# A change to a kernel

A Trainium2 kernel in raw Bass. Each change is traced through the code before it is run; then its result is given, and at the end why.

## The inputs

From the reference program:

~~~python
kernel_name = 'mk_conv_seq_d2_conv_nchw512_r2_a267be'
~~~

The reference program's inputs, by name, type and shape:

~~~text
x: float32 [8, 256, 32, 32]
L0_conv_gamma: float32 [256]
L0_conv_beta: float32 [256]
L0_conv_w_qkv: float32 [768, 256]
L0_conv_b_qkv: float32 [768]
L0_conv_w_proj: float32 [256, 256]
L0_conv_b_proj: float32 [256]
L1_conv_gn_w: float32 [256]
L1_conv_gn_b: float32 [256]
L1_conv_qkv_w: float32 [768, 256]
L1_conv_proj_w: float32 [256, 256]
L1_conv_proj_b: float32 [256]
~~~

## The kernel

This version passes the check below. Parts that the changes do not touch are left out, as marked.

~~~python
from contextlib import ExitStack
import numpy as np
import concourse.bass as bass
from concourse import mybir
F32 = mybir.dt.float32
F32R = mybir.dt.float32r
ALU = mybir.AluOpType
ACT = mybir.ActivationFunctionType
AX = mybir.AxisListType
LAYERS, B, C, S = 2, 8, 256, 1024
HEADS, GROUPS = 8, 32
EPS = 1e-5
HD = C // HEADS
SCALE = float(HD) ** -0.5
P = 128
CT = C // P
HG = HEADS // CT
NT = S // P
HALF = 512
NH = S // HALF
BLOCKS = LAYERS * B
SLOTS = BLOCKS * CT
UNITS = NH * NT * HG
KROWS = 3 * HD
MROW = KROWS
POOLED = 7
POOLED_END = (6, 6, 4)
QUARTERS = 2 * NH
STAGE_DMAS = 2 * 3
ROW_DMAS = 16 * (NT // NH)
RING = 3
TILES = 6
MAX_GROUP = HG * NH
LEAD = 8
AHEAD = NT * HG + LEAD
LATER = 1
PV_AT = 3
PV_TILES = 2
DENSE_AT = (6, 9)
SUMS_AT = 19
SUMS_AT_END = 11
ROWS_AT = 7
START_PARTS = (0, 2, 1, 3)
V_AT, QK_AT = (1, 3, 5, 7), (1, 3)
V_OUT_AFTER, LOW_AFTER = (3, 5), (7, 11, 15, 19)
BUSY = 3, 12
STATS_AT = (37, 39, 42, 44)
GN_AT = 6
NORMALISE_AT = (13, 17, 25, 29)
LOOP_FROM, LOOP_SLOTS = 1, 4
LOOPS = (SLOTS - 4) // LOOP_SLOTS
HALVES = NH * SLOTS
END = HALVES - len(POOLED_END)
def pooled_in(half):
    return POOLED if half < END else POOLED_END[half - END]
def added(half, k):
    return sum(pooled_in(h) - 1 for h in range(half)) + k
def summed_at(half):
    hf = half % NH
    return half // NH + hf, (SUMS_AT if half < END else SUMS_AT_END) + (1 - hf) * UNITS // NH
class Slot:
    def __init__(self, n, j, phase):
        self.n, self.j = n, j
        self.g = phase % 2
        self.qk = phase % 2
        self.v = (phase // 2) % 2
        self.phase = phase
def plain(n):
    return Slot(n, n // 2, n % 4)
def looped(i, k):
    return Slot(LOOP_SLOTS * i + LOOP_FROM + k, 2 * i + (LOOP_FROM + k) // 2, (LOOP_FROM + k) % 4)
def write_slots(slot):
    for n in range(SLOTS):
        slot(plain(n), first=n == 0, has_next=n + 1 < SLOTS, has_second=n + 2 < SLOTS, has_third=n + 3 < SLOTS)
def max_unit_at(n, u):
    w = AHEAD + u
    return (n, w) if w < UNITS else (n + 1, w - UNITS)
def row_at(slot_n, u):
    e = (AHEAD + u) // MAX_GROUP
    return NT * slot_n + e
def max_ring():
    order = [("max", w) for w in range(AHEAD)]
    for n in range(SLOTS):
        for u in range(UNITS):
            w = UNITS * n + AHEAD + u
            if w < UNITS * SLOTS:
                order.append(("max", w))
            order += [("sums", half) for half in range(max(0, NH * n - 1), NH * n + NH) if summed_at(half) == (n, u)]
    order.append(("sums", HALVES - 1))
    return order
MAX_RING = max_ring()
MAX_PLACE = {use: place for place, use in enumerate(MAX_RING)}
def maxima_to(w):
    return w + 1 - AHEAD
def rows_to(row):
    return row + 1 - AHEAD // MAX_GROUP
def dense_at(u, later=0):
    v = u - later - DENSE_AT[0]
    step, part = divmod(v, 2 * HG)
    if part not in (0, DENSE_AT[1] - DENSE_AT[0]):
        return None, None
    return step, int(part > 0)
def attention_layers(nc, x, w_qkv, w_proj, pars, bias_v, bias_proj, group_in, out):
    nc.disable_value_cache = True
    ctx = ExitStack()
    with ctx:
        def sb(name, shape, dt=F32):
            return ctx.enter_context(nc.sbuf_tensor(name, shape, dt))
        def bank(name):
            return ctx.enter_context(nc.psum_tensor(name, [P, HALF], F32))
        def sem(name):
            return ctx.enter_context(nc.semaphore(name))
        between = nc.dram_tensor("between", [B, CT, P, S], F32).ap()
        wq = sb("wq", [P, CT, 3 * C])
        wp = sb("wp", [P, CT, C])
        bv = sb("bv", [P, HALF])
        par = sb("par", [P, 2, 8])
# ... lines 118 to 134 left out
        stage = {w: sb("stage_" + w, [P, S], F32R) for w in ("qh", "ql", "kh", "kl")}
        qs = [sb(f"qs{b}", [P, HG, S], F32R) for b in range(2)]
        ks = [sb(f"ks{b}", [P, HG, S], F32R) for b in range(2)]
        v = [sb(f"v{b}", [P, NT, C]) for b in range(2)]
        pt = [sb(f"pt{b}", [P, HG, HALF]) for b in range(TILES)]
# ... lines 140 to 147 left out
        ps_s = ctx.enter_context(nc.psum_tensor("ps_s", [P, 2 * RING * HALF], F32))
        def score_bank(b):
            return ps_s[:, b * HALF:(b + 1) * HALF]
        ps_m = [score_bank(b) for b in range(RING)]
        ps_t = [score_bank(b) for b in (4, 5, 3)]
        ps_v = bank("ps_v")
        ps_d = bank("ps_d")
        loaded = sem("constants_loaded")
        weights = sem("weights_loaded")
        wproj_loaded = sem("wproj_loaded")
        x_loaded = sem("x_loaded")
        res_loaded = sem("res_loaded")
        stored = sem("stored")
        staged = [sem(f"staged_head{h}") for h in range(HG)]
        constants_set = sem("constants_set")
        ones_row_set = sem("ones_row_set")
        bn_done = sem("bn_done")
        mv_done = sem("mv_done")
        mv_summed = sem("mv_summed")
        gm_ready = sem("gm_ready")
        gm_done = sem("gm_done")
        gn_step = sem("gn_step")
        xn_done = sem("xn_done")
        qk_ready = sem("qk_ready")
        qkh_done = sem("qkh_done")
        qkl_done = sem("qkl_done")
        v_ready = sem("v_ready")
        v_done = sem("v_done")
        proj_ready = sem("proj_ready")
        proj_done = sem("proj_done")
        sm_ready = sem("sm_ready")
        max_done = sem("max_done")
        wide_done = sem("wide_done")
        neg_done = sem("neg_done")
        row_loaded = [sem(f"row_loaded_head{h}") for h in range(HG)]
        st_ready = sem("st_ready")
        exp_done = sem("exp_done")
        pv_done = sem("pv_done")
        pool_added = sem("pool_added")
        last_tile_added = sem("last_tile_added")
        sum_ready = sem("sum_ready")
        raw_done = sem("raw_done")
        divide_step = sem("divide_step")
        norm_done = sem("norm_done")
        start_banks = [ps_d] + ps_m
        last_bank = ps_m[(MAX_PLACE["sums", HALVES - 1] + 1) % RING]
        def tile_of(half, t):
            return pt[(NT * half + t) % TILES]
        block = ctx.enter_context(nc.Block())
        @block.sync
        def _(sp):
            def load_block(layer, src, image, parity):
                for ct in range(CT):
                    sp.dma_start(xn[parity][:, ct, :], src[image, ct]).then_inc(x_loaded, 16)
                sp.dma_start(par[:, parity, :], pars[layer]).then_inc(x_loaded, 16)
            def load_weights(layer):
                sp.dma_start(wq[:, :, :], w_qkv[layer]).then_inc(weights, 16)
                sp.dma_start(bv[:, :], bias_v[layer]).then_inc(weights, 16)
            def load_residual(layer, src, image):
                for ct in range(CT):
                    sp.dma_start(res[:, NH * ct:NH * ct + NH, :],
                                 src[image, ct].rearrange("p (h s) -> p h s", h=NH)).then_inc(res_loaded, 16)
                sp.dma_start(bp[:, :], bias_proj[layer]).then_inc(res_loaded, 16)
            def store_piece(dst, j, image, piece):
                sp.wait_ge(proj_done, CT * NH * j + piece + 1)
                h, ct = piece // CT, piece % CT
                sp.dma_start(dst[image, ct][:, h * HALF:(h + 1) * HALF],
                             res[:, NH * ct + h, :]).then_inc(stored, 16)
            def stage_head(n, b, h):
                if h == 0:
                    sp.wait_ge(qkl_done, 4 * n + 4)
                for dst, parts in ((ks[b], ("kh", "kl", "kh")), (qs[b], ("qh", "qh", "ql"))):
                    for r, part in enumerate(parts):
                        sp.dma_start(dst[HD * r:HD * (r + 1), h, :].bitcast(F32),
                                     stage[part][HD * h:HD * (h + 1), :].bitcast(F32)).then_inc(staged[h], 16)
            def load_row(row, b, e):
                hf, h = e // HG, e % HG
                if row < AHEAD // MAX_GROUP:
                    sp.wait_ge(wide_done, NT // NH * (row + 1))
                else:
                    sp.wait_ge(neg_done, rows_to(row))
                for t in range(NT // NH):
                    c = hf * HALF + t * P
                    sp.dma_start(qs[b][MROW:MROW + 1, h, c:c + P].bitcast(F32), neg_max[:, h, t:t + 1].bitcast(F32),
                                 allow_slow_non_contiguous=True).then_inc(row_loaded[h], 16)
            def slot_row(s, u, has_next=True):
                e = row_at(0, u)
                if e < NT:
                    load_row(row_at(s.n, u), s.qk, e)
                elif has_next:
                    load_row(row_at(s.n, u), 1 - s.qk, e - NT)
# ... lines 239 to 244 left out
            def stage_queries(h):
                for r, part in enumerate(("qh", "qh", "ql")):
                    sp.dma_start(qs[0][HD * r:HD * (r + 1), h, :].bitcast(F32),
                                 stage[part][HD * h:HD * (h + 1), :].bitcast(F32)).then_inc(staged[h], 16)
            def stage_keys(h, rows):
                for r in rows:
                    part = ("kh", "kl", "kh")[r]
                    sp.dma_start(ks[0][HD * r:HD * (r + 1), h, :].bitcast(F32),
                                 stage[part][HD * h:HD * (h + 1), :].bitcast(F32)).then_inc(staged[h], 16)
            sp.wait_ge(qkl_done, NH)
            stage_queries(0)
            sp.wait_ge(qkl_done, 2 * NH)
            stage_keys(0, (0, 1))
            stage_queries(1)
# ... lines 259 to 263 left out
            def slot(s, next_layer=None, dsrc=None, ddst=None, done_layer=None, has_next=True):
                if has_next and not (isinstance(s.n, int) and s.n == 0):
                    sp.wait_ge(st_ready, UNITS * s.n)
                for u in range(0, UNITS, MAX_GROUP):
                    if has_next and u < HG * MAX_GROUP:
                        stage_head(s.n + 1, 1 - s.qk, u // MAX_GROUP)
                    slot_row(s, u + ROWS_AT, has_next)
                    piece = u // MAX_GROUP
                    if s.g == 1 and piece == LOAD_AT and next_layer is not None:
                        sp.wait_ge(qkl_done, 4 * (2 * s.j + 2))
                        load_block(next_layer, x if next_layer == 0 else between, s.j + 2 - B * next_layer, s.v)
                    if s.g == 1 and piece == RESIDUAL_AT:
                        if not (isinstance(s.j, int) and s.j == 0):
                            sp.wait_ge(stored, 16 * CT * NH * s.j)
                        load_residual(done_layer, dsrc, s.j - B * done_layer)
                    if s.g == 0 and ddst is not None and piece < CT * NH:
                        store_piece(ddst, s.j - 1, s.j - 1 - B * done_layer, piece)
            def body(i, next_layer, done_layer):
                dsrc, ddst = (x, between) if done_layer == 0 else (between, out)
                for k in range(LOOP_SLOTS):
                    s = looped(i, k)
                    if isinstance(i, int) and s.n == 2 * B - 2:
                        sp.wait_ge(qk_ready, 4 * 2 * B)
                        sp.wait_ge(v_done, 4 * B)
                        load_weights(1)
                    slot(s, next_layer, dsrc, ddst, done_layer)
                    if isinstance(i, int) and s.g == 0 and s.j == B:
                        sp.dma_start(wp[:, :, :], w_proj[1]).then_inc(wproj_loaded, 16)
# ... lines 292 to 305 left out
        def _(pe):
            def scores_t(s, u, has_third):
                hf, t, h = u // (NT * HG), u // HG % NT, u % HG
                if UNITS * s.n + u >= RING:
                    pe.wait_ge(exp_done, UNITS * s.n + u - RING + 1)
                else:
                    pe.wait_ge(wide_done, AHEAD // 2 - (0 if u == 2 else 2))
                if t == 0:
                    pe.wait_ge(row_loaded[h], ROW_DMAS * (NH * s.n + hf + 1))
                pe.matmul(ps_t[(UNITS * s.n + u) % RING][:, :], ks[s.qk][0:KROWS + 1, h, t * P:(t + 1) * P],
                          qs[s.qk][0:KROWS + 1, h, hf * HALF:(hf + 1) * HALF],
                          start=True, stop=True).then_inc(st_ready, 1)
            def max_bank_free(place):
                if place >= RING:
                    kind, number = MAX_RING[place - RING]
                    if kind == "max" and number < AHEAD:
                        pe.wait_ge(wide_done, number // 2 + 1)
                    elif kind == "max":
                        pe.wait_ge(max_done, maxima_to(number))
                    else:
                        pe.wait_ge(norm_done, number + 1)
            def scores_for_max(slot_n, slot_qk, u):
                n, w = max_unit_at(slot_n, u)
                b = slot_qk if w >= AHEAD else 1 - slot_qk
                hf, h, t, kf = w // (NT * HG), w // MAX_GROUP % HG, w // NH % (NT // NH), w % NH
                if w % MAX_GROUP == 0 and hf == 0:
                    pe.wait_ge(staged[h], 16 * STAGE_DMAS * (n + 1))
                place = MAX_PLACE["max", UNITS * n + w]
                max_bank_free(place)
                c = hf * HALF + t * P
                pe.matmul(ps_m[place % RING][:, :], qs[b][0:KROWS, h, c:c + P],
                          ks[b][0:KROWS, h, kf * HALF:(kf + 1) * HALF],
                          start=True, stop=True).then_inc(sm_ready, 1)
            def weighted_values(s, hf, t):
                half = NH * s.n + hf
                pe.wait_ge(exp_done, HG * (NT * half + t + 1))
                if t == 0:
                    if isinstance(half, int) and half == 0:
                        pe.wait_ge(qkl_done, 4 + 3)
                    else:
                        pe.wait_ge(raw_done, half)
                    if hf == 0:
                        pe.wait_ge(v_done, 4 * s.j + 4)
                        if s.g == 0 and 0 < s.n < SLOTS - 2:
                            pe.wait_ge(gm_done, s.j + 2)
                for h in range(HG):
                    c = (s.g * HG + h) * HD
                    mm = pe.matmul(ps_v[HD * h:HD * (h + 1), :], v[s.v][:, t, c:c + HD],
                                   tile_of(half, t)[:, h, :], start=(t == 0), stop=(t == NT - 1))
                mm.then_inc(pv_done, 1)
            def sums(half, tiles, first=True, last=True):
# ... lines 357 to 370 left out
                if last:
                    mm.then_inc(sum_ready, 1)
            def project_qk(g, parity, r, kt, bank=ps_d):
                which, hf = r // NH, r % NH
                c = which * C + g * P
                mm = pe.matmul(bank[:, :], wq[:, kt, c:c + P], xn[parity][:, kt, hf * HALF:(hf + 1) * HALF],
                               start=(kt == 0), stop=(kt == CT - 1))
                if kt == CT - 1:
                    mm.then_inc(qk_ready, 1)
            def project_v(parity, r, t, bank=ps_d):
                for kt in range(CT):
                    mm = pe.matmul(bank[:, t * C:(t + 1) * C], xn[parity][:, kt, (2 * r + t) * P:(2 * r + t + 1) * P],
                                   wq[:, kt, 2 * C:3 * C], start=(kt == 0), stop=(kt == CT - 1))
                if t == 1:
                    mm.then_inc(v_ready, 1)
            def project_out(piece, kt, bank=ps_d):
                hf, ct = piece // CT, piece % CT
                mm = pe.matmul(bank[:, :], wp[:, kt, ct * P:(ct + 1) * P],
                               att[:, kt, hf * HALF:(hf + 1) * HALF], start=(kt == 0), stop=(kt == CT - 1))
                if kt == CT - 1:
                    mm.then_inc(proj_ready, 1)
            def group_stats(j, bank):
                pe.wait_ge(mv_summed, j + 1)
                mm = pe.matmul(bank[:, 0:2 * CT], group[:, :], channel_mv[:, :, :], start=True, stop=True)
                mm.then_inc(gm_ready, 1)
            def dense(s, u, first, has_next, has_second):
# ... lines 397 to 404 left out
                if step < 4:
                    if s.g == 0 and not first:
                        if part == 0:
                            if r == 0:
                                pe.wait_ge(qkl_done, 4 * (s.n + 1) + 4)
                            else:
                                pe.wait_ge(proj_done, 4 * (s.j - 1) + r)
                            pe.wait_ge(norm_done, NH * s.n - 1 + r // CT)
                            if r == 0 and s.j == B + 1:
                                pe.wait_ge(wproj_loaded, 32)
                        project_out(r, part)
                    if s.g == 1 and has_second:
                        if part == 0:
                            if r == 0:
                                pe.wait_ge(qkl_done, 4 * (s.n + 1) + 4)
                            else:
                                pe.wait_ge(v_done, 4 * (s.j + 1) + r)
                        project_v(1 - s.v, r, part)
                elif has_second:
                    if part == 0:
                        if r:
                            pe.wait_ge(qkl_done, 4 * (s.n + 2) + r)
                        elif s.g == 1:
                            pe.wait_ge(v_done, 4 * (s.j + 1) + 4)
                        else:
                            pe.wait_ge(xn_done, CT * NH * (s.j + 2))
                            if s.n == 2 * B - 2:
                                pe.wait_ge(weights, 64)
                            if not first:
                                pe.wait_ge(proj_done, 4 * s.j)
                    project_qk(s.g, 1 - s.v, r, part)
                elif not has_next and LAST_OUT <= step < LAST_OUT + CT:
# ... lines 437 to 440 left out
                    project_out(piece, part)
            def slot(s, first=False, has_next=True, has_second=True, has_third=True):
                prev = None if first else Slot(s.n - 1, s.j - (1 - s.g), (s.phase + 3) % 4)
                for u in range(UNITS):
                    scores_t(s, u, has_third)
                    dense(s, u, first, has_next, has_second)
                    if s.g == 0 and has_second and not first and u == GN_AT:
                        pe.wait_ge(raw_done, NH * s.n)
                        group_stats(s.j + 1, ps_v)
                    if has_next or AHEAD + u < UNITS:
                        scores_for_max(s.n, s.qk, u)
                    for half in range(max(0, NH * s.n - 1), NH * s.n + 1):
                        if summed_at(half) == (s.n, u):
                            if half < END:
                                sums(half, (ALL_BUT_LAST,))
                            else:
                                sums(half, (*range(pooled_in(half), NT), POOLED_TILES))
                    if not has_next and u == LAST_SUMS_AT:
                        sums(HALVES - 1, (*range(POOLED_END[-1], NT - 2), POOLED_TILES), last=False)
                    if u % (PV_TILES * HG) == PV_AT:
                        for done in range(u // HG - PV_TILES, u // HG):
                            if done >= 0:
                                weighted_values(s, done // NT, done % NT)
                            elif not first:
                                weighted_values(prev, NH - 1, NT + done)
                    if not has_next and u == LAST_KT0_AT:
                        pe.wait_ge(proj_done, 4 * (BLOCKS - 1) + CT)
                        pe.wait_ge(norm_done, HALVES - 2)
                        project_out(CT, 0)
                    if not has_next and u == LAST_KT0_AT + 1:
                        max_bank_free(MAX_PLACE["sums", HALVES - 1] + 1)
                        project_out(CT + 1, 0, last_bank)
            def keep_busy(count):
                for _ in range(count):
                    pe.matmul(ps_t[0][:, 0:P], group[:, :], group[:, :], start=True, stop=True)
            START_BANKS = (ps_v, ps_d)
            def scores_for_wide_max(w, last=True):
                h, t, kf = w // MAX_GROUP, w // NH % (NT // NH), w % NH
                if w % MAX_GROUP == 0:
                    pe.wait_ge(staged[h % HG], 16 * STAGE_DMAS)
                if w % 2 == 0 and w >= 2 * RING:
                    pe.wait_ge(wide_done, w // 2 - RING + 1)
                hf, h = h // HG, h % HG
                c = hf * HALF + t * P
                mm = pe.matmul(score_bank(w % (2 * RING)), qs[0][0:KROWS, h, c:c + P],
                               ks[0][0:KROWS, h, kf * HALF:(kf + 1) * HALF], start=True, stop=True)
                if last:
                    mm.then_inc(sm_ready, 1)
            pe.wait_ge(loaded, 16)
            keep_busy(BUSY[0])
            group_stats(0, ps_v)
            keep_busy(BUSY[1])
            pe.wait_ge(weights, 32)
            pe.wait_ge(wproj_loaded, 16)
            for r in range(4):
                if r < NH:
                    pe.wait_ge(xn_done, CT * (r + 1))
                for kt in range(CT):
                    project_qk(0, 0, r, kt, start_banks[r])
                if r == 1:
                    pe.wait_ge(gm_done, 1)
                    group_stats(1, ps_v)
            for r, bank in enumerate(START_BANKS):
                if r == 0:
                    pe.wait_ge(gm_done, 2)
                else:
                    pe.wait_ge(qkl_done, 1)
                for t in range(2):
                    project_v(0, r, t, bank)
            for w in range(AHEAD):
                group_of, place = divmod(w, MAX_GROUP)
                if w >= MAX_GROUP and place not in QK_AT:
                    scores_for_wide_max(w, last=False)
                scores_for_wide_max(w)
                if group_of == 0 and place in V_AT:
                    r, t = 2 + V_AT.index(place) // 2, V_AT.index(place) % 2
                    if t == 0:
                        pe.wait_ge(v_done, r - 1)
                    project_v(0, r, t, START_BANKS[r % 2])
                if group_of >= 1 and place in QK_AT:
                    r, kt = group_of - 1, QK_AT.index(place)
                    if kt == 0:
                        if r < 2:
                            pe.wait_ge(v_done, 3 + r)
                        else:
                            pe.wait_ge(qkl_done, 4 + r - 1)
                    project_qk(1, 0, r, kt, START_BANKS[r % 2])
            pe.wait_ge(ones_row_set, 2)
            write_slots(slot)
            last = plain(SLOTS - 1)
            for t in range(NT - PV_TILES, NT):
                sums(HALVES - 1, (t,), first=False, last=t == NT - 1)
                weighted_values(last, NH - 1, t)
            pe.wait_ge(norm_done, HALVES)
            project_out(CT, 1)
            project_out(CT + 1, 1, last_bank)
        @block.scalar
        def _(act):
            def exp(s, u):
                half_of, t, h = u // (NT * HG), u // HG % NT, u % HG
                half = NH * s.n + half_of
                before = NT * half + t - TILES
                if h == 0 and before >= 0:
                    act.wait_ge(pv_done, before + 1)
                    old, k = divmod(before, NT)
                    if k < pooled_in(old):
                        act.wait_ge(pool_added, added(old, max(1, k)))
                    elif old < END:
                        act.wait_ge(last_tile_added, 16 * (old + 1))
                    else:
                        act.wait_ge(sum_ready, old + 1)
                act.wait_ge(st_ready, UNITS * s.n + u + 1)
                act.activation(tile_of(half, t)[:, h, :], ps_t[(UNITS * s.n + u) % RING][:, :], ACT.Exp, scale=SCALE).then_inc(exp_done, 1)
            def values_out(half):
                act.wait_ge(pv_done, NT * half + NT)
                if not (isinstance(half, int) and half == 0):
                    act.wait_ge(norm_done, half)
                act.activation(raw[:, :], ps_v[:, :], ACT.Identity).then_inc(raw_done, 1)
            def qk_high(n, g, parity, r, bank=ps_d):
                which, hf = r // NH, r % NH
                if r == 0 and not (isinstance(n, int) and n == 0):
                    for h in range(HG):
                        act.wait_ge(staged[h], 16 * STAGE_DMAS * n)
                act.wait_ge(qk_ready, 4 * n + r + 1)
                dst = stage["qh" if which == 0 else "kh"]
                act.activation(dst[:, hf * HALF:(hf + 1) * HALF], bank[:, :], ACT.Identity,
                               bias=par[:, parity, 4 + 2 * which + g:5 + 2 * which + g]).then_inc(qkh_done, 1)
            def group_stats_out(j, bank):
                act.wait_ge(gm_ready, j + 1)
                act.activation(gm[:, :, :], bank[:, 0:2 * CT].rearrange("p (c k) -> p c k", c=CT),
                               ACT.Identity).then_inc(gm_done, 1)
            def normalise(j, parity, part):
                ct, cols = part // NH, slice(part % NH * HALF, (part % NH + 1) * HALF)
                act.wait_ge(gn_step, GN_STEPS * (j + 1))
                act.activation(xn[parity][:, ct, cols], xn[parity][:, ct, cols], ACT.Identity,
                               scale=gn_a[:, ct:ct + 1], bias=gn_c[:, ct:ct + 1]).then_inc(xn_done, 1)
            def slot(s, first=False, has_next=True, has_second=True, has_third=True):
                for u in range(UNITS):
                    exp(s, u)
                    if u == PV_AT + LATER and not first:
                        values_out(NH * s.n - 1)
                    if u == PV_AT + LATER + UNITS // NH:
                        values_out(NH * s.n)
                    if s.g == 0 and has_second and not first and u == GN_AT + LATER:
                        group_stats_out(s.j + 1, ps_v)
                    if s.g == 0 and has_second and not first and u in NORMALISE_AT:
                        normalise(s.j + 1, 1 - s.v, NORMALISE_AT.index(u))
                    step, part = dense_at(u, LATER)
                    if part == 1 and step < 0 and has_next and not first:
                        qk_high(s.n + 1, 1 - s.g, s.v if s.g == 0 else 1 - s.v, 3)
                    if part == 1 and step >= 4 and has_second:
                        qk_high(s.n + 2, s.g, 1 - s.v, step - 4)
            group_stats_out(0, ps_v)
            for part in START_PARTS:
                normalise(0, 0, part)
            for r in range(4):
                qk_high(0, 0, 0, r, start_banks[r])
                if r == 1:
                    group_stats_out(1, ps_v)
            act.wait_ge(qkl_done, 2 * NH)
            for h, rows in ((0, (2,)), (1, (0, 1, 2)), (2, (0, 1, 2))):
                for r in rows:
                    part = ("kh", "kl", "kh")[r]
                    act.dma_start(ks[0][HD * r:HD * (r + 1), h, :].bitcast(F32),
                                  stage[part][HD * h:HD * (h + 1), :].bitcast(F32)).then_inc(staged[h], 16)
            for r in range(4):
                qk_high(1, 1, 0, r, ps_v if r % 2 == 0 else ps_d)
                normalise(1, 1, r)
            write_slots(slot)
            values_out(NH * SLOTS - 1)
        @block.vector
        def _(dve):
            def max_unit(slot_n, u):
                n, w = max_unit_at(slot_n, u)
                e, t, kf = w // MAX_GROUP, w // NH % (NT // NH), w % NH
                dve.wait_ge(sm_ready, UNITS * n + w + 1)
                if w % MAX_GROUP == 0 and rows_to(NT * n + e - 2) > 0:
                    dve.wait_ge(neg_done, rows_to(NT * n + e - 2))
                dve.tensor_reduce(raw_max[:, e % 2, t, kf:kf + 1], ps_m[MAX_PLACE["max", UNITS * n + w] % RING][:, :],
# ... lines 620 to 627 left out
            def wide_max(p):
                e, t = divmod(p, NT // NH)
                dve.wait_ge(sm_ready, 2 * p + 2)
                if t == 0 and e >= HG:
                    dve.wait_ge(row_loaded[e % HG], ROW_DMAS)
                b = 2 * p % (2 * RING)
                dve.tensor_reduce(neg_max[:, e % HG, t:t + 1], ps_s[:, b * HALF:(b + 2) * HALF], AX.X, ALU.max,
                                  negate=True).then_inc(wide_done, 1)
            def qk_low(n, g, parity, r, bank=ps_d):
                which, hf = r // NH, r % NH
                cols = slice(hf * HALF, (hf + 1) * HALF)
                hi, lo = (stage["qh"], stage["ql"]) if which == 0 else (stage["kh"], stage["kl"])
                dve.wait_ge(qkh_done, 4 * n + r + 1)
                dve.scalar_tensor_tensor(out=lo[:, cols], in0=bank[:, :],
                                         scalar=par[:, parity, 4 + 2 * which + g:5 + 2 * which + g],
                                         in1=hi[:, cols].bitcast(F32), op0=ALU.add,
                                         op1=ALU.subtract).then_inc(qkl_done, 1)
            def v_out(j, parity, r, bank=ps_d):
                dve.wait_ge(v_ready, 4 * j + r + 1)
                if r == 0 and j == B:
                    dve.wait_ge(weights, 64)
                dve.tensor_tensor(v[parity][:, 2 * r:2 * r + 2, :], bank[:, :].rearrange("p (t c) -> p t c", t=2),
                                  bv[:, :].rearrange("p (t c) -> p t c", t=2), ALU.add).then_inc(v_done, 1)
            def channel_stats(j, parity, part):
                ct, hf = part // NH, part % NH
                if part == 0:
                    dve.wait_ge(x_loaded, 48 * (j + 1))
                dve.bn_stats(stats[:, ct, hf, :], xn[parity][:, ct, hf * HALF:(hf + 1) * HALF]).then_inc(bn_done, 1)
            def add_quarters(j):
                dve.wait_ge(mv_done, MV_STEPS * (j + 1))
                dve.tensor_reduce(channel_mv[:, :, :], mv[:, :, :, :].rearrange("p c q k -> p c k q"),
                                  AX.X, ALU.add).then_inc(mv_summed, 1)
            def divide(half, g, hf):
                bank = MAX_PLACE["sums", half] % RING
                dve.wait_ge(sum_ready, half + 1)
                dve.transpose(turned[:, :], ps_m[bank][:, :]).then_inc(divide_step, 1)
                dve.wait_ge(divide_step, 3 * half + 1)
                dve.reciprocal(rden[:, :], turned[:, 0:HALF:HD]).then_inc(divide_step, 1)
                dve.wait_ge(divide_step, 3 * half + 2)
                dve.transpose(ps_m[bank][:, :], rden[:, :].unsqueeze(2).to_broadcast([P, HALF // HD, HD]))\
                   .then_inc(divide_step, 1)
                dve.wait_ge(raw_done, half + 1)
                dve.wait_ge(divide_step, 3 * half + 3)
                dve.tensor_tensor(att[:, g, hf * HALF:(hf + 1) * HALF], raw[:, :], ps_m[bank][:, :],
                                  ALU.mult).then_inc(norm_done, 1)
            def project_out(j, piece, bank=ps_d):
                hf, ct = piece // CT, piece % CT
                if piece == 0:
                    dve.wait_ge(res_loaded, 48 * (j + 1))
                dve.wait_ge(proj_ready, 4 * j + piece + 1)
                r = res[:, NH * ct + hf, :]
                dve.scalar_tensor_tensor(out=r, in0=bank[:, :], scalar=bp[:, ct:ct + 1], in1=r,
                                         op0=ALU.add, op1=ALU.add).then_inc(proj_done, 1)
            def slot(s, first=False, has_next=True, has_second=True, has_third=True):
                for u in range(UNITS):
                    step, part = dense_at(u, LATER)
                    if part == 1 and 0 <= step < 4:
                        if s.g == 0 and not first:
                            project_out(s.j - 1, step)
                        if s.g == 1 and has_second:
                            v_out(s.j + 1, 1 - s.v, step)
                    if part == 1 and not has_next and LAST_OUT <= step < LAST_OUT + CT:
                        project_out(s.j, step - LAST_OUT)
                    step, part = dense_at(u, 2 * LATER)
                    if part == 1 and step < 0 and has_next and not first:
                        qk_low(s.n + 1, 1 - s.g, s.v if s.g == 0 else 1 - s.v, 3)
                    if part == 1 and step >= 4 and has_second:
                        qk_low(s.n + 2, s.g, 1 - s.v, step - 4)
                    if has_next or AHEAD + u < UNITS:
                        max_unit(s.n, u)
                    for half in range(max(0, NH * s.n - 1), NH * s.n + 1):
                        if summed_at(half) == (s.n, u):
                            if half % NH == 0 and s.g == 0 and not first:
                                dve.wait_ge(proj_ready, 4 * s.j)
                            divide(half, half // NH % CT, half % NH)
                    if s.g == 1 and has_third and u in STATS_AT:
                        channel_stats(s.j + 2, s.v, STATS_AT.index(u))
                    if s.g == 1 and has_third and u == QUARTERS_AT:
                        add_quarters(s.j + 2)
            for part in range(CT * NH):
                channel_stats(0, 0, part)
            add_quarters(0)
            for part in range(CT * NH):
                channel_stats(1, 1, part)
            add_quarters(1)
            for r in range(4):
                qk_low(0, 0, 0, r, start_banks[r])
            dve.wait_ge(weights, 32)
            v_out(0, 0, 0, ps_v)
            v_out(0, 0, 1, ps_d)
            for p in range(AHEAD // 2):
                wide_max(p)
                for r, after in enumerate(V_OUT_AFTER):
                    if p == after:
                        v_out(0, 0, r + 2, ps_v if r % 2 == 0 else ps_d)
                for r, after in enumerate(LOW_AFTER):
                    if p == after:
                        qk_low(1, 1, 0, r, ps_v if r % 2 == 0 else ps_d)
            write_slots(slot)
            divide(HALVES - 1, 1, NH - 1)
            project_out(BLOCKS - 1, CT)
            project_out(BLOCKS - 1, CT + 1, last_bank)
        @block.gpsimd
        def _(pool):
            def mean_square(j):
                pool.wait_ge(bn_done, CT * NH * (j + 1))
                parts = stats[:, :, :, :].rearrange("p c h (o k) -> p c (h o) k", o=2)
                mean, m2 = parts[:, :, :, 1], parts[:, :, :, 2]
                pool.tensor_tensor(sq4[:, :, :], mean, mean, ALU.mult).then_inc(mv_done, 1)
                pool.tensor_tensor(mv[:, :, :, 1], m2, inv_count[:, :, :], ALU.mult).then_inc(mv_done, 1)
                pool.tensor_copy(mv[:, :, :, 0], mean).then_inc(mv_done, 1)
                pool.wait_ge(mv_done, MV_STEPS * j + 3)
                pool.tensor_tensor(mv[:, :, :, 1], mv[:, :, :, 1], sq4[:, :, :], ALU.add).then_inc(mv_done, 1)
            def scale_and_shift(j, parity):
                pool.wait_ge(gm_done, j + 1)
                step = [0]
                def then(ins):
                    ins.then_inc(gn_step, 1)
                    step[0] += 1
                    pool.wait_ge(gn_step, GN_STEPS * j + step[0])
                then(pool.tensor_tensor(sq[:, :], gm[:, :, 0], gm[:, :, 0], ALU.mult))
                then(pool.tensor_tensor(var[:, :], gm[:, :, 1], sq[:, :], ALU.subtract))
                then(pool.tensor_tensor(var[:, :], var[:, :], eps[:, :], ALU.add))
                then(pool.tensor_tensor(rstd[:, :], var[:, :], neg_half[:, :], ALU.pow))
                then(pool.tensor_tensor(gn_a[:, :], rstd[:, :], par[:, parity, 0:2], ALU.mult))
                then(pool.tensor_tensor(sq[:, :], gm[:, :, 0], gn_a[:, :], ALU.mult))
                then(pool.tensor_tensor(gn_c[:, :], par[:, parity, 2:4], sq[:, :], ALU.subtract))
            def add(half, hf, t):
                pool.wait_ge(exp_done, HG * (NT * half + t + 1))
                if t == 1:
                    if not (isinstance(half, int) and half < NH):
                        pool.wait_ge(sum_ready, half - 1)
                    a = tile_of(half, 0)
                else:
                    pool.wait_ge(pool_added, added(half, t - 1))
                    a = acc[hf]
                pool.tensor_tensor(acc[hf][:, :, :], a[:, :, :], tile_of(half, t)[:, :, :], ALU.add).then_inc(pool_added, 1)
            def add_last_tile(half, hf):
                pool.wait_ge(exp_done, HG * (NT * half + NT))
                pool.wait_ge(pool_added, added(half, POOLED - 1))
                pool.dma_start(acc[hf][:, :, :], tile_of(half, POOLED)[:, :, :], accum_op=ALU.add).then_inc(last_tile_added, 16)
            def slot(s, first=False, has_next=True, has_second=True, has_third=True):
                if s.g == 0 and has_second and not first:
                    scale_and_shift(s.j + 1, 1 - s.v)
                for hf in range(NH):
                    for t in range(1, pooled_in(NH * s.n + hf)):
                        add(NH * s.n + hf, hf, t)
                        if s.g == 1 and has_third and hf == 1 and t == 3:
                            mean_square(s.j + 2)
                    if NH * s.n + hf < END:
                        add_last_tile(NH * s.n + hf, hf)
            for tile, value in ((ones, 1.0), (neg_half, -0.5), (eps, EPS)):
                pool.memset(tile[:, :], value).then_inc(constants_set, 1)
            pool.memset(inv_count[:, :, :], QUARTERS / S).then_inc(constants_set, 1)
            pool.wait_ge(constants_set, 4)
            mean_square(0)
            scale_and_shift(0, 0)
            mean_square(1)
            scale_and_shift(1, 1)
            for b in range(2):
                pool.memset(ks[b][MROW:MROW + 1, :, :].bitcast(F32), 1.0).then_inc(ones_row_set, 1)
                pool.wait_ge(ones_row_set, b + 1)
            write_slots(slot)
MV_STEPS = 4
GN_STEPS = 7
LAST_OUT = 5
LOAD_AT, RESIDUAL_AT = 2, 4
QUARTERS_AT = 60
LAST_SUMS_AT = 59
LAST_KT0_AT = 60
POOLED_TILES, ALL_BUT_LAST = -1, -2
_OUT = (B, C, 32, 32)
def kernel(x, L0_conv_gamma, L0_conv_beta, L0_conv_w_qkv, L0_conv_b_qkv, L0_conv_w_proj, L0_conv_b_proj,
# ... lines 801 to 803 left out
    def tiles(a):
        return np.ascontiguousarray(a.reshape(CT, P, -1).transpose(1, 0, 2))
    def qkv(w):
        return tiles(w.reshape(HEADS, 3, HD, C).transpose(3, 1, 0, 2).reshape(C, 3 * C))
    def columns(a):
        return a.reshape(CT, P).T
# ... lines 810 to 813 left out
    arrays = {
# ... lines 815 to 819 left out
        "bias_v_dram": np.stack([np.ascontiguousarray(np.broadcast_to(np.tile(bias[2], HALF // C), (P, HALF)))
# ... lines 821 to 826 left out
    args = [nc.dram_tensor(name, a.shape, F32, kind="ExternalInput").ap() for name, a in arrays.items()]
    out = nc.dram_tensor("out_dram", [B, CT, P, S], F32, kind="ExternalOutput").ap()
# ... lines 829 to 832 left out
~~~

## The check

Each version is built for the chip and then run in the instruction-level simulator with its race detector on. The run must end, and the outputs must be finite and agree with the reference within bounds. A version can fail by a data race, a semaphore race, a deadlock, NaN or inf, wrong values, a read of memory that it has not written, or a refusal by the build. The simulator fills memory that was never written with NaN and refuses most reads of bytes that still belong to an earlier tile.

## Change 1, to the kernel above

~~~diff
--- before.py
+++ after.py
@@ -41,8 +41,9 @@
 SUMS_AT_END = 11
 ROWS_AT = 7
 START_PARTS = (0, 2, 1, 3)
-V_AT, QK_AT = (1, 3, 5, 7), (1, 3)
-V_OUT_AFTER, LOW_AFTER = (3, 5), (7, 11, 15, 19)
+V_AT, QK_AT, V_NEXT_AT = (1, 3, 5, 7), (1, 3), (5, 7)
+TWICE_AT = (0, 4)
+POOL_STAGED = (1, 2)
 BUSY = 3, 12
 STATS_AT = (37, 39, 42, 44)
 GN_AT = 6
@@ -159,6 +160,7 @@
         res_loaded = sem("res_loaded")
         stored = sem("stored")
         staged = [sem(f"staged_head{h}") for h in range(HG)]
+        keys_staged = sem("keys_staged_by_pool")
         constants_set = sem("constants_set")
         ones_row_set = sem("ones_row_set")
         bn_done = sem("bn_done")
@@ -178,6 +180,8 @@
         sm_ready = sem("sm_ready")
         max_done = sem("max_done")
         wide_done = sem("wide_done")
+        v_copied = sem("v_copied")
+        qk_full = sem("qk_full")
         neg_done = sem("neg_done")
         row_loaded = [sem(f"row_loaded_head{h}") for h in range(HG)]
         st_ready = sem("st_ready")
@@ -191,6 +195,11 @@
         norm_done = sem("norm_done")
         start_banks = [ps_d] + ps_m
         last_bank = ps_m[(MAX_PLACE["sums", HALVES - 1] + 1) % RING]
+        whole = pt[TILES - 1]
+        def wait_staged(engine, h, n):
+            if h in POOL_STAGED and n == 1:
+                engine.wait_ge(keys_staged, 16 * STAGE_DMAS // 2 * (POOL_STAGED.index(h) + 1))
+            engine.wait_ge(staged[h], 16 * (STAGE_DMAS * n - (STAGE_DMAS // 2 if h in POOL_STAGED else 0)))
         def tile_of(half, t):
             return pt[(NT * half + t) % TILES]
         block = ctx.enter_context(nc.Block())
@@ -329,7 +338,7 @@
                 b = slot_qk if w >= AHEAD else 1 - slot_qk
                 hf, h, t, kf = w // (NT * HG), w // MAX_GROUP % HG, w // NH % (NT // NH), w % NH
                 if w % MAX_GROUP == 0 and hf == 0:
-                    pe.wait_ge(staged[h], 16 * STAGE_DMAS * (n + 1))
+                    wait_staged(pe, h, n + 1)
                 place = MAX_PLACE["max", UNITS * n + w]
                 max_bank_free(place)
                 c = hf * HALF + t * P
@@ -341,7 +350,7 @@
                 pe.wait_ge(exp_done, HG * (NT * half + t + 1))
                 if t == 0:
                     if isinstance(half, int) and half == 0:
-                        pe.wait_ge(qkl_done, 4 + 3)
+                        pe.wait_ge(qk_full, 4)
                     else:
                         pe.wait_ge(raw_done, half)
                     if hf == 0:
@@ -413,7 +422,7 @@
                             if r == 0 and s.j == B + 1:
                                 pe.wait_ge(wproj_loaded, 32)
                         project_out(r, part)
-                    if s.g == 1 and has_second:
+                    if s.g == 1 and has_second and s.n > 1:
                         if part == 0:
                             if r == 0:
                                 pe.wait_ge(qkl_done, 4 * (s.n + 1) + 4)
@@ -477,7 +486,7 @@
             def scores_for_wide_max(w, last=True):
                 h, t, kf = w // MAX_GROUP, w // NH % (NT // NH), w % NH
                 if w % MAX_GROUP == 0:
-                    pe.wait_ge(staged[h % HG], 16 * STAGE_DMAS)
+                    wait_staged(pe, h % HG, 1)
                 if w % 2 == 0 and w >= 2 * RING:
                     pe.wait_ge(wide_done, w // 2 - RING + 1)
                 hf, h = h // HG, h % HG
@@ -509,22 +518,27 @@
                     project_v(0, r, t, bank)
             for w in range(AHEAD):
                 group_of, place = divmod(w, MAX_GROUP)
-                if w >= MAX_GROUP and place not in QK_AT:
+                if w >= MAX_GROUP and place in TWICE_AT:
                     scores_for_wide_max(w, last=False)
                 scores_for_wide_max(w)
                 if group_of == 0 and place in V_AT:
                     r, t = 2 + V_AT.index(place) // 2, V_AT.index(place) % 2
                     if t == 0:
-                        pe.wait_ge(v_done, r - 1)
+                        pe.wait_ge(v_copied, r - 1)
                     project_v(0, r, t, START_BANKS[r % 2])
                 if group_of >= 1 and place in QK_AT:
                     r, kt = group_of - 1, QK_AT.index(place)
-                    if kt == 0:
-                        if r < 2:
-                            pe.wait_ge(v_done, 3 + r)
-                        else:
-                            pe.wait_ge(qkl_done, 4 + r - 1)
-                    project_qk(1, 0, r, kt, START_BANKS[r % 2])
+                    if kt == 0 and r == 0:
+                        pe.wait_ge(v_copied, 3)
+                    elif kt == 0:
+                        pe.wait_ge(qk_full, r)
+                    project_qk(1, 0, r, kt, ps_v)
+                if group_of >= 1 and place in V_NEXT_AT:
+                    r, t = group_of - 1, V_NEXT_AT.index(place)
+                    if t == 0:
+                        pe.wait_ge(v_copied, 4 + r)
+                        pe.wait_ge(xn_done, CT * NH + CT * (r // 2 + 1))
+                    project_v(1, r, t, ps_d)
             pe.wait_ge(ones_row_set, 2)
             write_slots(slot)
             last = plain(SLOTS - 1)
@@ -540,6 +554,8 @@
                 half_of, t, h = u // (NT * HG), u // HG % NT, u % HG
                 half = NH * s.n + half_of
                 before = NT * half + t - TILES
+                if h == 0 and half == 0 and t == TILES - 1:
+                    act.wait_ge(qkl_done, 4 + 4)
                 if h == 0 and before >= 0:
                     act.wait_ge(pv_done, before + 1)
                     old, k = divmod(before, NT)
@@ -560,7 +576,7 @@
                 which, hf = r // NH, r % NH
                 if r == 0 and not (isinstance(n, int) and n == 0):
                     for h in range(HG):
-                        act.wait_ge(staged[h], 16 * STAGE_DMAS * n)
+                        wait_staged(act, h, n)
                 act.wait_ge(qk_ready, 4 * n + r + 1)
                 dst = stage["qh" if which == 0 else "kh"]
                 act.activation(dst[:, hf * HALF:(hf + 1) * HALF], bank[:, :], ACT.Identity,
@@ -597,15 +613,30 @@
                 qk_high(0, 0, 0, r, start_banks[r])
                 if r == 1:
                     group_stats_out(1, ps_v)
+            def v_copy(j, parity, r, bank):
+                act.wait_ge(v_ready, 4 * j + r + 1)
+                act.activation(v[parity][:, 2 * r:2 * r + 2, :], bank[:, :].rearrange("p (t c) -> p t c", t=2),
+                               ACT.Identity).then_inc(v_copied, 1)
+            def qk_whole(g, r, bank):
+                which = r // NH
+                act.wait_ge(qk_ready, 4 + r + 1)
+                act.activation(whole[:, r, :], bank[:, :], ACT.Identity,
+                               bias=par[:, 0, 4 + 2 * which + g:5 + 2 * which + g]).then_inc(qk_full, 1)
             act.wait_ge(qkl_done, 2 * NH)
-            for h, rows in ((0, (2,)), (1, (0, 1, 2)), (2, (0, 1, 2))):
-                for r in rows:
-                    part = ("kh", "kl", "kh")[r]
-                    act.dma_start(ks[0][HD * r:HD * (r + 1), h, :].bitcast(F32),
-                                  stage[part][HD * h:HD * (h + 1), :].bitcast(F32)).then_inc(staged[h], 16)
+            act.dma_start(ks[0][HD * 2:HD * 3, 0, :].bitcast(F32), stage["kh"][0:HD, :].bitcast(F32)).then_inc(staged[0], 16)
+            act.wait_ge(weights, 32)
+            for r in range(2):
+                v_copy(0, 0, r, ps_v if r == 0 else ps_d)
+            normalise(1, 1, START_PARTS[0])
+            normalise(1, 1, START_PARTS[1])
+            v_copy(0, 0, 2, ps_v)
+            normalise(1, 1, START_PARTS[2])
+            v_copy(0, 0, 3, ps_d)
+            normalise(1, 1, START_PARTS[3])
             for r in range(4):
-                qk_high(1, 1, 0, r, ps_v if r % 2 == 0 else ps_d)
-                normalise(1, 1, r)
+                qk_high(1, 1, 0, r, ps_v)
+                qk_whole(1, r, ps_v)
+                v_copy(1, 1, r, ps_d)
             write_slots(slot)
             values_out(NH * SLOTS - 1)
         @block.vector
@@ -684,7 +715,7 @@
                     if part == 1 and 0 <= step < 4:
                         if s.g == 0 and not first:
                             project_out(s.j - 1, step)
-                        if s.g == 1 and has_second:
+                        if s.g == 1 and has_second and s.n > 1:
                             v_out(s.j + 1, 1 - s.v, step)
                     if part == 1 and not has_next and LAST_OUT <= step < LAST_OUT + CT:
                         project_out(s.j, step - LAST_OUT)
@@ -712,17 +743,8 @@
             add_quarters(1)
             for r in range(4):
                 qk_low(0, 0, 0, r, start_banks[r])
-            dve.wait_ge(weights, 32)
-            v_out(0, 0, 0, ps_v)
-            v_out(0, 0, 1, ps_d)
             for p in range(AHEAD // 2):
                 wide_max(p)
-                for r, after in enumerate(V_OUT_AFTER):
-                    if p == after:
-                        v_out(0, 0, r + 2, ps_v if r % 2 == 0 else ps_d)
-                for r, after in enumerate(LOW_AFTER):
-                    if p == after:
-                        qk_low(1, 1, 0, r, ps_v if r % 2 == 0 else ps_d)
             write_slots(slot)
             divide(HALVES - 1, 1, NH - 1)
             project_out(BLOCKS - 1, CT)
@@ -766,6 +788,20 @@
                 pool.wait_ge(exp_done, HG * (NT * half + NT))
                 pool.wait_ge(pool_added, added(half, POOLED - 1))
                 pool.dma_start(acc[hf][:, :, :], tile_of(half, POOLED)[:, :, :], accum_op=ALU.add).then_inc(last_tile_added, 16)
+            def add_bias(j, parity, r):
+                pool.wait_ge(v_copied, 4 * j + r + 1)
+                values = v[parity][:, 2 * r:2 * r + 2, :]
+                pool.tensor_tensor(values, values, bv[:, :].rearrange("p (t c) -> p t c", t=2), ALU.add).then_inc(v_done, 1)
+            def qk_rest(r):
+                which, hf = r // NH, r % NH
+                cols = slice(hf * HALF, (hf + 1) * HALF)
+                hi, lo = (stage["qh"], stage["ql"]) if which == 0 else (stage["kh"], stage["kl"])
+                pool.wait_ge(qkh_done, 4 + r + 1)
+                pool.wait_ge(qk_full, r + 1)
+                if r == 0:
+                    for h in range(HG):
+                        wait_staged(pool, h, 1)
+                pool.tensor_tensor(lo[:, cols], whole[:, r, :], hi[:, cols].bitcast(F32), ALU.subtract).then_inc(qkl_done, 1)
             def slot(s, first=False, has_next=True, has_second=True, has_third=True):
                 if s.g == 0 and has_second and not first:
                     scale_and_shift(s.j + 1, 1 - s.v)
@@ -780,13 +816,24 @@
                 pool.memset(tile[:, :], value).then_inc(constants_set, 1)
             pool.memset(inv_count[:, :, :], QUARTERS / S).then_inc(constants_set, 1)
             pool.wait_ge(constants_set, 4)
+            for b in range(2):
+                pool.memset(ks[b][MROW:MROW + 1, :, :].bitcast(F32), 1.0).then_inc(ones_row_set, 1)
+                pool.wait_ge(ones_row_set, b + 1)
             mean_square(0)
             scale_and_shift(0, 0)
             mean_square(1)
             scale_and_shift(1, 1)
-            for b in range(2):
-                pool.memset(ks[b][MROW:MROW + 1, :, :].bitcast(F32), 1.0).then_inc(ones_row_set, 1)
-                pool.wait_ge(ones_row_set, b + 1)
+            pool.wait_ge(qkl_done, 2 * NH)
+            for h in POOL_STAGED:
+                for r, part in enumerate(("kh", "kl", "kh")):
+                    pool.dma_start(ks[0][HD * r:HD * (r + 1), h, :].bitcast(F32),
+                                   stage[part][HD * h:HD * (h + 1), :].bitcast(F32)).then_inc(keys_staged, 16)
+            pool.wait_ge(weights, 32)
+            for r in range(4):
+                add_bias(0, 0, r)
+            for r in range(4):
+                qk_rest(r)
+                add_bias(1, 1, r)
             write_slots(slot)
 MV_STEPS = 4
 GN_STEPS = 7
~~~

### Trace

1. Hunks in order.
 - Constants: `V_NEXT_AT`, `TWICE_AT`, `POOL_STAGED = (1, 2)` are added and `V_OUT_AFTER`, `LOW_AFTER` removed.
 - Semaphores `keys_staged`, `v_copied`, `qk_full` are added, along with `whole = pt[5]` and helper `wait_staged`.
 - PE: staging waits go through the helper, half 0 of `weighted_values` waits `qk_full`, and `project_v` is skipped in slot 1.
 - PE prologue: duplicates only at places 0 and 4, second q/k projection only in `ps_v`, image 1's values in `ps_d`.
 - ACT: a wait before `pt[5]`, `v_copy`, `qk_whole`, normalise reordered, and only one key DMA kept.
 - DVE: prologue `v_out` and `qk_low(1, ...)` removed, and slot 1's `v_out` skipped.
 - Pool: `add_bias`, `qk_rest`, six key DMAs, and the ones-row memsets moved earlier.

2. Value counts. `v_ready` gets 4 from image 0 and 4 from image 1 (groups 1 to 4, t=1 at place 7). `v_copied` reaches 8 on ACT. `v_done` reaches 8 through `add_bias`. PE slot 1 step 4 waits `v_done` 4*(0+1)+4 = 8, which is met. In slot 3 `v_out(2, ...)` waits `v_ready` 9, the next increment. Pool's eight increments precede DVE's, since slot 1 waits for 8. The counts agree.

3. Banks in the prologue. `project_v(0,2)` in `ps_v` waits `v_copied` 1; `project_v(0,3)` in `ps_d` waits 2, meaning copy 1 out of `ps_d`. `project_qk` r=0 in `ps_v` waits 3, copy 2. For r=1..3 it waits `qk_full` r, incremented after both ACT readers of `ps_v`. `project_v(1,r)` in `ps_d` waits 4+r, the previous copy from that bank. Both banks are handed over properly.

4. Are image 1's columns ready? `START_PARTS` is (0,2,1,3), so the first two parts are half 0 of both ct. For r=0,1 the wait is 4+2=6 and columns 0..511 are read; for r=2,3 it is 8. That matches.

5. Who frees `ps_d` for slot 0 step 4 (u=38)? Its last reader is ACT's `v_copy(1,1,3)`. PE at u=38 has passed `exp_done` >= 36 in `scores_t`, and those exps follow the copy on ACT, a strict FIFO engine. For `ps_v`, `weighted_values` waits `qk_full` 4.

6. Slot 1 loses the wait `qkl_done` 12, which released `ps_d` after `qk_low(2, ..., 3)` at u=3. At u=38 PE has passed `max_bank_free` waits on maxima that DVE issued many units after u=3. DVE is FIFO too, so the bank is free by then.

7. `whole` is `pt[5]`, [128, 4, 512], one plane per r. Writers: `qk_whole`. Reader: `qk_rest`, after `qk_full` r+1. The first exp into it is half 0, t=5 (u=20), after `act.wait_ge(qkl_done, 4 + 4)`, the end of Pool's fourth read. The result `(ps+bias)-hi` is the same arithmetic as before. Operands of `qk_rest` and `add_bias` are all in SBUF, so Pool's lack of PSUM access is respected. The Trainium skill does not say whether Pool may write the float32r `lo`; DVE wrote that dtype.

8. Lost DVE wait `weights` 32: `v_out(2)` reads `bv` after `v_ready` 9, and PE had waited `weights` 32. Also `par[:,0]` and `xn[0]` are reloaded after `qkl_done` 8, which follows `qk_whole` and every use of `xn[0]` in the prologue. Those are closed.

9. Cycles. Pool's key DMAs follow `scale_and_shift(1,1)`, which needs `gm_done` 2, made by ACT before its normalise of image 1. ACT's `v_copy(0,2)` needs PE places 1 and 3 of group 0, which need head 0 only. PE group 2 place 1 (w=17) waits `qk_full` 1, whose `qk_high(1)` needs head 3 staged by SP; some SP lines are left out, but nothing printed ties them to a later PE step. No cycle shows.

10. Staging counts. Head 0: SP 5 plus ACT 1, giving 96. Heads 1 and 2: 3 query DMAs by SP, 48 on `staged[h]`, matching 16*(6-3). For n=2 the value is 144 = 48+96. `stage_head` later adds 6 each. The totals hold.

11. Now `keys_staged`. Pool issues without any wait between them:
`for h in POOL_STAGED: for r, part in enumerate(("kh", "kl", "kh")): pool.dma_start(...).then_inc(keys_staged, 16)`.
That is six DMAs, three for head 1 then three for head 2, up to 96 in all. PE at w=8 calls `wait_staged(pe, 1, 1)`: `wait_ge(keys_staged, 48)`. Can the 48 come from other increments than head 1's? The Trainium skill's DMA page says that all 16 engines post their own +1 on this path, that engines finish independently, and that two DMAs in flight on one semaphore can satisfy a wait before the earlier one has landed. Ten engines that are ahead by all six DMAs give 60 while the others have posted none. The other half of the wait, `staged[1]` >= 48, covers SP's query DMAs only. Nothing else orders head 1's keys before PE reads `ks[0][0:96, 1, ...]`.

12. Comparison with the neighbours. `staged` and `row_loaded` have one semaphore per head, each waited at its full count; `wide_max` waits `row_loaded[0]` >= 64 before row 4 reuses it; `last_tile_added` has one DMA outstanding at each wait. The 48 of 96 is thus new among the printed staging waits. `x_loaded` at 48 may be similar, but SP's initial loads are left out. The waits of ACT and Pool pass through 48 to 96 before any write, so they are sound; only PE's head 1 wait is exposed.

13. Weighing. Values, banks, counts and progress all close. The remaining fault is the intermediate wait on `keys_staged`, which head 2's increments can meet. It should be reported as a semaphore race at PE's w=8, ahead of any data effect. The doubt is whether the detector treats DMAs of one Pool queue as finishing in order; if so, this version would pass. The forecast is a semaphore race, with moderate confidence.

Verdict before the run: it fails with a semaphore race (chance of passing: 42 in 100).

### Result

The version failed with a semaphore race.

~~~text
SemaphoreRace: PE (I-2487) waits for semaphore $110 keys_staged_by_pool >= 48, which can be met by Pool (I-27332) (incremented it to 16), Pool (I-27333) (incremented it to 32), Pool (I-27334) (incremented it to 48) and also by Pool (I-27335) (incremented it to 64), Pool (I-27336) (incremented it to 80), Pool (I-27337) (incremented it to 96): on hardware the wait may pass after either.
~~~

## Trying a fix

Step 11 found it: PE (I-2487) waits for 48; I-27332 to I-27334 are head 1's key DMAs, I-27335 to I-27337 head 2's, on one `keys_staged`. Each head needs its own semaphore, waited at its full 48. No other printed staging wait shares the slip.

~~~diff
--- before.py
+++ after.py
@@ -161,5 +161,5 @@
         stored = sem("stored")
         staged = [sem(f"staged_head{h}") for h in range(HG)]
-        keys_staged = sem("keys_staged_by_pool")
+        keys_staged = [sem(f"keys_staged_by_pool_head{h}") for h in POOL_STAGED]
         constants_set = sem("constants_set")
         ones_row_set = sem("ones_row_set")
@@ -199,5 +199,5 @@
         def wait_staged(engine, h, n):
             if h in POOL_STAGED and n == 1:
-                engine.wait_ge(keys_staged, 16 * STAGE_DMAS // 2 * (POOL_STAGED.index(h) + 1))
+                engine.wait_ge(keys_staged[POOL_STAGED.index(h)], 16 * STAGE_DMAS // 2)
             engine.wait_ge(staged[h], 16 * (STAGE_DMAS * n - (STAGE_DMAS // 2 if h in POOL_STAGED else 0)))
         def tile_of(half, t):
@@ -828,5 +828,5 @@
                 for r, part in enumerate(("kh", "kl", "kh")):
                     pool.dma_start(ks[0][HD * r:HD * (r + 1), h, :].bitcast(F32),
-                                   stage[part][HD * h:HD * (h + 1), :].bitcast(F32)).then_inc(keys_staged, 16)
+                                   stage[part][HD * h:HD * (h + 1), :].bitcast(F32)).then_inc(keys_staged[POOL_STAGED.index(h)], 16)
             pool.wait_ge(weights, 32)
             for r in range(4):
~~~

Each of the two semaphores receives exactly three increments of 16, and every wait asks for all 48, so head 2's DMAs can no longer stand in for head 1's. Each head's waits on PE, ACT and Pool stay reachable. One more semaphore is used, a small risk. The larger doubt is a second fault that the first message hid, in the rewritten prologue or in lines left out, though the printed bank, value and staging handovers recount correctly. Chance of passing: 84 in 100.

The patched version passed the check.

The run confirms that one semaphore per head, waited at its full 48, removes the reported race, and no second fault showed in the simulator; the patched version was not run on a chip. The patch cures the fault. It adds no wait, keeps all six Pool DMAs in flight and gives up no part of the change, at the price of one more semaphore. The try's sentence that no other printed staging wait shares the slip is too broad: through the same helper ACT also waited for 48 of the 96. There the wait for head 2's 96 followed before any write, so no data depended on the 48 alone, and the patch mends that wait along with PE's.

## Why change 1 failed

The Trainium skill's DMA page gives the deciding rule: a DMA posts its 16 as single increments from engines that finish independently, so of DMAs in flight together on one semaphore, with no wait ordering one behind another, only the full count shows that the data has landed. Before the change each head's six DMAs had `staged[h]` to themselves, waited at 96.

A chip could be harmed too (not run): nothing else orders head 1's key rows before PE's matmul.

The trace in hindsight. Steps 11 and 12 decided it, and they hold: the count in flight, the missing order for head 1's keys, and, as far as the data goes, the restriction to PE's wait. By the count alone, ACT's wait for 48 could be met by head 2's increments in the same way.

The failing result settles step 13's doubt, whether the detector takes DMAs of one Pool queue as finishing in order: it does not. The patched version keeps `qk_rest`, so its pass also settles, for the build and the simulator, step 7's question about Pool writing the float32r `lo`.

Step 9's claim that no cycle shows and step 12's remark on `x_loaded` rested partly on left-out SP lines. The patched version keeps those lines, so neither a deadlock nor a semaphore race on `x_loaded` came of them in the simulator.

To carry over. When a change puts several unwaited DMAs on one semaphore, compare each wait with the count that the semaphore reaches once all that can be in flight at that moment have landed. A wait below that count does not show that the earlier DMAs have landed, even when one queue issued them in order, unless the later ones are issued only once the earlier ones are known to have landed.
